# A change to a kernel

A Trainium2 kernel in raw Bass. Each change is traced through the code before it is run; then its result is given, and at the end why.

## The inputs

From the reference program:

~~~python
kernel_name = 'mk_gnn_resnorm_d4_gnn_r32_4f6c92'
~~~

The reference program's inputs, by name, type and shape:

~~~text
x: float32 [50000, 128]
src: int32 [25000]
dst: int32 [25000]
edge_attr_64: float32 [25000, 64]
L0_gnn_W1: float32 [128, 64]
L0_gnn_al1: float32 [4, 16]
L0_gnn_ar1: float32 [4, 16]
L0_gnn_b1: float32 [64]
L0_gnn_W2: float32 [64, 128]
L0_gnn_al2: float32 [1, 128]
L0_gnn_ar2: float32 [1, 128]
L0_gnn_b2: float32 [128]
L1_gnn_W: float32 [128, 128]
L1_gnn_b: float32 [128]
L2_gnn_W1: float32 [192, 128]
L2_gnn_b1: float32 [128]
L2_gnn_W2: float32 [128, 128]
L2_gnn_b2: float32 [128]
L2_gnn_Wm: float32 [128, 128]
L2_gnn_bm: float32 [128]
L2_gnn_Wx: float32 [128, 128]
L2_gnn_bx: float32 [128]
L2_gnn_Ws: float32 [128, 128]
L2_gnn_bs: float32 [128]
L3_gnn_W: float32 [128, 128]
L3_gnn_att: float32 [1, 256]
L3_gnn_bias: float32 [128]
~~~

## The kernel

This version passes the check below. Parts that the changes do not touch are left out, as marked.

~~~python
from contextlib import ExitStack
import concourse.bass as bass
from concourse import mybir
F32 = mybir.dt.float32
BF16 = mybir.dt.bfloat16
I32 = mybir.dt.int32
U32 = mybir.dt.uint32
U8 = mybir.dt.uint8
ALU = mybir.AluOpType
ACT = mybir.ActivationFunctionType
X = mybir.AxisListType.X
P = 128
N, E, F = 50000, 25000, 128
HEADS, HID = 4, 16
HF = HEADS * HID
FW = HF + HEADS
PW = FW + HEADS
HW = HF + 1
EF = 64
GT = 4
GE = GT * P
NG = -(-E // GE)
NT = NG * GT
# ... lines 24 to 26 left out
RING = 4
# ... lines 28 to 42 left out
def program(nc, x, src, dst, ea, W1, al1, ar1, b1, W2, al2, ar2, b2, L1W, L1b,
            M1, m1, M2, m2, Mm, bm, Mx, bx, Ms, bs, W3, att, b4, out):
    def dram(name, shape, dt=F32):
        return nc.dram_tensor(name, shape, dt, kind="Internal").ap()
    hidden_t = dram("hidden_t", (N, HW))
    x1_t = dram("x1_t", (N, F))
    x3_t = dram("x3_t", (N, F))
# ... lines 50 to 55 left out
    with ExitStack() as ctx:
        def sb(name, shape, dt=F32):
            return ctx.enter_context(nc.sbuf_tensor(name, shape, dt))
# ... lines 59 to 62 left out
        before = sb("before", [P, NQ])
        after = sb("after", [P, NQ])
# ... lines 65 to 86 left out
        b1c = sb("b1c", [HF, 4])
# ... lines 88 to 91 left out
        hcol = sb("hcol", [HF, P])
        hconst = sb("hconst", [P, DK, HW])
# ... lines 94 to 110 left out
        endd = sb("endd", [P, 2])
        cont = sb("cont", [P, EP], U8)
        idx = sb("idx", [P, 4, NT + 8], I32)
# ... lines 114 to 120 stand in the diff
            return big[:, start * GE:start * GE + n]
        bload = part(0, 2 * F).rearrange("p (n f) -> p n f", f=F)
        alb = part(1, 2 * F).rearrange("p (n f) -> p n f", f=F)
        e_src, e_dst, e_prev, e_next = (part(2 + n, CH).bitcast(I32) for n in range(4))
# ... lines 125 to 134 left out
        ring = sb("ring", [P, RING, 2, GT, F])
        ringf = ring[:, :, :, :, :].rearrange("p r a t f -> p r a (t f)")
        outr = sb("outr", [P, RING, GT, F])
        outf = outr[:, :, :, :].rearrange("p r t f -> p r (t f)")
# ... lines 139 to 151 left out
        wide = [blocks[n].rearrange("p (h c) -> p h c", h=HEADS) for n in (0, 1, 2, 9, 4, 5, 6)]
# ... lines 153 to 173 left out
        alpha = sb("alpha", [P, NT, HEADS])
        own = sb("own", [P, NT])
        carry = sb("carry", [P, 4, HEADS])
# ... lines 177 to 184 left out
        def S(name):
            return sem_of(shared(name)[0])
        SHARED = {
            "in": (4, {"a": 2 * GT * 16, "c": GT * 16, "e": GT * 16, "g": GT * 16}),
# ... lines 189 to 195 stand in the diff
            "z": (1, {"d": 1, "e": 1, "f": 1, "h": 1}),
            "din": (4, {"n": 32, "m": 32}),
            "var": (1, {"d": 1, "e": 1, "f": 1, "h": 1}),
# ... lines 199 to 205 left out
        def shared(name):
            tag, _, kind = name.partition("_")
            slot = kind[-1] if kind[-1:].isdigit() else ""
            kind = kind[:-1] if slot else kind
# ... lines 210 to 216 stand in the diff
                    return "g_" + kind + slot, start
                start += per * uses
        def wait(eng, name, n):
            sem_name, start = shared(name)
            eng.wait_ge(sem_of(sem_name), n + start)
            if eng is nc.sync and not isinstance(n, int):
                pause(eng)
        def pause(eng):
            eng.sem_inc(idle, 1)
        phases = {}
        def arrive(eng):
            phases[eng] = phases.get(eng, 0) + 1
            eng.drain().then_inc(phase, 1)
        def barrier(eng):
            arrive(eng)
            eng.wait_ge(phase, 5 * phases[eng])
        def groups(eng, step):
            for j in range(RING):
                step(0, j)
            with eng.Fori(1, BODIES) as i:
                for j in range(RING):
                    step(i, j)
            step(BODIES, 0)
        def pipeline(eng, stages, between=()):
            least, most = min(lag for lag, _ in stages), max(lag for lag, _ in stages)
            def fixed(g):
                for lag, stage in stages:
                    if 0 <= g - lag < NG:
                        stage((g - lag) // RING, (g - lag) % RING)
            for g in range(least, RING):
                fixed(g)
            parts = max(len(between), 1)
            for n in range(parts):
                with eng.Fori(1 + (BODIES - 1) * n // parts, 1 + (BODIES - 1) * (n + 1) // parts) as i:
                    for j in range(RING):
                        for lag, stage in stages:
                            stage(i + (j - lag) // RING, (j - lag) % RING)
                if between:
                    between[n]()
            for g in range(NG - 1, NG + most):
                fixed(g)
        def count(eng, name, i, j, lag=0, per=1):
# ... lines 259 to 261 left out
            wait(eng, name, n * per)
        def slot_done(eng, name, i, j, per, lag=0):
# ... lines 264 to 266 left out
            wait(eng, f"{name}{j}", n * per)
        class Chain:
            def __init__(self, eng, name):
                self.eng, self.sem, self.n, self.base, self.per = eng, S(name), 0, 0, None
# ... lines 271 to 281 left out
            def hold(self):
                self.eng.wait_ge(self.sem, self.base + self.n)
# ... lines 284 to 286 left out
        def four(g):
            return bass.ds(g * GT, GT)
# ... lines 289 to 294 left out
        def prep_sync(sp):
# ... lines 296 to 322 left out
            for to, frm in edges:
                sp.dma_start(to, frm).then_inc(S("edges"), 16)
            for to, frm in loads:
                sp.dma_start(to, frm).then_inc(w, 16)
# ... lines 327 to 345 left out
        def prep_tensor(pe):
# ... lines 347 to 356 left out
            for m in range(6):
                if m % 2 == 0 and m:
                    pe.wait_ge(S("torow"), m)
# ... lines 360 to 363 left out
            pe.wait_ge(S("torow"), 6)
# ... lines 365 to 381 left out
            nc.tensor.matmul(bank[4][:, 0:HW], hcol[:], W2x[:, 0:HW], start=True, stop=True).then_inc(S("hrow0"), 1)
        rowsrc = [cv[:, 0, :], cv[:, 2, :], cv[:, 3, :], cv[:, 4, :], last, cv[:, 5, :]]
        raw4 = [msg[:, 0, n, :] for n in range(4)]
        def prep_vector(v):
# ... lines 386 to 411 left out
            for to, frm in ((penf, keepf), (penb, keepb), (headp, head), (tailp, tail)):
                c.do(v.tensor_scalar(to[:], frm[:], -1.0, BIG, ALU.add, ALU.mult))
# ... lines 414 to 437 left out
            for m in range(6):
                v.wait_ge(S("rowps"), m + 1)
                to = idx[:, m, GT:GT + NT] if m < 4 else (lastR if m == 4 else invR)[:, :]
                to = to.rearrange("p (q r) -> p r q", r=2)
# ... lines 442 to 448 stand in the diff
            for n, to in ((0, W1x[:, HF:FW]), (1, W1r[:])):
                c.link(v.tensor_tensor(tmpw[:, 0:HF], W1x[:, 0:HF], alb[:, 0, n * HF:(n + 1) * HF], ALU.mult))
                c.link(v.tensor_reduce(to, tmpw[:, 0:HF].rearrange("p (h d) -> p h d", h=HEADS), X, ALU.add))
            c.do(v.tensor_copy(W2x[:, 0:HF], ident[0:HF, 0:HF]))
            for n in range(2):
                c.link(v.tensor_tensor(tmpw[0:HF, :], W2_s[0:HF, :], hT[0:HF, 0, n, 0:F], ALU.mult))
                c.link(v.tensor_reduce(W2x[:, HF + n:HF + n + 1], tmpw[0:HF, :], X, ALU.add))
# ... lines 456 to 489 left out
            v.tensor_scalar(hcol[:], ones[0:HF, :], b1c[:, 3:4], None, ALU.mult).then_inc(S("hcol"), 1)
            v.wait_ge(S("hrow0"), 1)
            for n in range(DK):
                c.do(v.tensor_copy(hconst[:, n, :], bank[4][:, 0:HW]))
            c.hold()
        def prep_scalar(a):
# ... lines 496 to 528 stand in the diff
                s = j % 2
                count(v, tag + "_z", i, j)
                for k in range(GT):
                    ins = v.bn_stats(stats[:, k, :], z[:, s, k, :])
                ins.then_inc(S(tag + "_bn"), 1)
            return stage
        def norm_var(v, tag):
            def stage(i, j):
                count(v, tag + "_bn", i, j)
                pause(v)
# ... lines 539 to 542 left out
        def norm_rate(v, tag):
            def stage(i, j):
                count(v, tag + "_sd", i, j)
                count(v, tag + "_row", i, j, 2)
                v.reciprocal(rn[:, j % 2, :, 0], sd[:, 0:GT]).then_inc(S(tag + "_rc"), 1)
            return stage
# ... lines 549 to 555 left out
        def norm_mask(v):
            def stage(i, j):
                s = j % 2
                count(v, "e_rm", i, j)
                v.tensor_tensor(rn[:, s], rn[:, s], lastR[:, four(RING * i + j)].unsqueeze(2).to_broadcast([P, GT, 2]),
# ... lines 561 to 571 left out
        def softmax_tensor(pe, turn, nh, lg, work, spread):
            ee, fs, bs_ = work[3], work[4], work[5]
            fm, bm_ = work[1], work[2]
            if spread is not None:
                kind = spread[0]
# ... lines 577 to 607 left out
        def softmax_vector(v, turn, nh, work, spread, guard, to):
# ... lines 609 to 620 left out
            if spread is not None:
                kind = spread[0]
# ... lines 623 to 696 left out
        def is_last(i):
            return isinstance(i, int) and i == BODIES
        def dense_load(sp, tag, i, j):
            if not is_last(i):
                sp.dma_start(xin[j], xmain[:, bass.ds((RING * i + j) * DK, DK), :]).then_inc(S(f"{tag}_din{j}"), 32)
# ... lines 702 to 710 left out
        def stat_turn(i, j):
            wait(nc.tensor, f"n_din{j}", 32 * (i + 1))
# ... lines 713 to 728 left out
        def statistics(v):
            def stage(i, j):
                s = j % 2
                cols = bass.ds((RING * i + j) * DK, DK)
                wait(v, f"n_din{j}", 32 * (i + 1))
                count(v, "n_moments", i, j, 1)
                for k in range(DK):
                    ins = v.bn_stats(stats[:, k, :], xin[j][:, k, :])
                ins.then_inc(S("n_seen"), 1)
                count(v, "n_cross", i, j, 2)
                for k in range(DP, DK):
                    for n in range(4):
                        at = (k - DP) * 4 + n
                        ins = v.tensor_tensor_reduce(waste[at // DK][:, at % DK, :], xin[j][:, k, :], biasc[:, n, :],
                                                     1.0 / F, 0.0, ALU.mult, ALU.add, dotv[:, s, k - DP, n:n + 1])
                ins.then_inc(S("n_dotv"), 1)
                count(v, "n_dmm", i, j)
                pause(v)
                v.tensor_copy(cross[:, bass.ds((RING * i + j) * DK, DP), :],
                              bank[4 + s][:, 0:4 * DP].rearrange("p (k n) -> p k n", n=4)).then_inc(S("n_dots"), 1)
                count(v, "n_dotv", i, j)
                pause(v)
                v.tensor_copy(cross[:, bass.ds((RING * i + j) * DK + DP, DK - DP), :], dotv[:, s]) \
                    .then_inc(S("n_cross"), 1)
                count(v, "n_seen", i, j)
                count(v, "n_stat", i, j, 2)
                pause(v)
                for k in range(DK):
                    ins = v.bn_aggr(mv[:, s, k, :], stats[:, k, :])
                ins.then_inc(S("n_moments"), 1)
                count(v, "n_moments", i, j)
                pause(v)
                v.tensor_copy(stat[:, cols, :], mv[:, s]).then_inc(S("n_stat"), 1)
            return stage
        def rates_vector(v):
            c = Chain(v, "rates_dve")
            var, w, r, root = temps
            def layer(n):
                def step():
                    c.hold()
                    c.link(v.scalar_tensor_tensor(var, cross[:, :, n], 2.0, w if n else stat[:, :, 1],
                                                  ALU.mult, ALU.add))
                    v.tensor_scalar(var, var, BB[:, 5 * n:5 * n + 1], None, ALU.add).then_inc(S("rates_var"), 1)
                    v.wait_ge(S("rates_root"), n + 1)
                    here = (rates[:, 0, :], r, rates[:, 3, :], rate4)[n]
                    c.link(v.reciprocal(here, rates[:, 2, :] if n == 1 else root))
                    for m in range(n + 1, 4):
                        c.do(v.scalar_tensor_tensor(cross[:, :, m], cross[:, :, m], BB[:, 4 * n + m:4 * n + m + 1],
                                                    here, ALU.add, ALU.mult))
                    if n < 3:
                        c.link(v.tensor_tensor(w, here, here, ALU.mult))
                        c.do(v.tensor_tensor(w, w, var, ALU.mult))
                    if n == 0:
                        c.do(v.scalar_tensor_tensor(rates[:, 1, :], stat[:, :, 0], -1.0, here, ALU.mult, ALU.mult))
                    if n == 2:
                        c.do(v.tensor_tensor(here, here, r, ALU.mult))
                    c.hold()
                return step
            return [layer(n) for n in range(4)]
        def rates_scalar(a):
            var, root = temps[0], temps[3]
            def layer(n):
                def step():
                    a.wait_ge(S("rates_var"), n + 1)
                    if n == 2:
                        a.wait_ge(S("rates_root"), 2)
                    nc.scalar.activation(rates[:, 2, :] if n == 1 else root, var, ACT.Sqrt, bias=epsc[:]) \
                        .then_inc(S("rates_root"), 1)
# ... lines 797 to 803 left out
        def last_sync(sp, tag):
            def load(i, j):
                count(sp, tag + "_y", i, j, RING)
                main, tail_too = last_columns(x3_t, i, j, tag)
                done = S(f"{tag}_in{j}")
                if tail_too:
                    sp.dma_start(ring[:, j, 1, 0:DTAIL, :], main).then_inc(done, 16)
                    sp.dma_start(ring[0:NTAIL, j, 1, DTAIL, :], x3_t[NJ * P:N, :]).then_inc(done, 16)
                else:
                    sp.dma_start(ring[:, j, 1, :, :], main).then_inc(done, 32)
            def store(i, j):
                count(sp, tag + "_y", i, j)
                main, tail_too = last_columns(out, i, j, tag)
                done = S(f"{tag}_out{j}")
                if tail_too:
                    sp.dma_start(main, y4[j][:, 0:DTAIL, :]).then_inc(done, 16)
                    sp.dma_start(out[NJ * P:N, :], y4[j][0:NTAIL, DTAIL, :]).then_inc(done, 16)
                else:
                    sp.dma_start(main, y4[j]).then_inc(done, 32)
            return load, store
        def last_ended(sp, tag):
            for j in range(RING):
                wait(sp, f"{tag}_out{j}", 32 * (BODIES + (j == 0)))
        def last_sum(v, tag):
            def stage(i, j):
                count(v, tag + "_y", i, j, RING)
                pause(v)
                start = (RING * i + j) * DH + (NG * DH if tag == "q" else 0)
                v.tensor_copy(rate[:, j, 0, 0:DH], rate4[:, bass.ds(start, DH)]).then_inc(S(tag + "_rate"), 1)
                wait(v, f"{tag}_in{j}", 32 * (i + 1))
                v.tensor_tensor(ring[:, j, 1], ring[:, j, 1], biasc[:, 3:4, :].to_broadcast([P, DH, F]), ALU.add) \
                    .then_inc(S(tag + "_s"), 1)
            return stage
        def last_rows(a, tag):
            def stage(i, j):
# ... lines 839 to 841 left out
                for k in range(DH):
                    ins = nc.scalar.activation(y4[j][:, k, :], ring[:, j, 1, k, :], ACT.Copy,
                                               scale=rate[:, j, 0, k:k + 1])
                ins.then_inc(S(tag + "_y"), 1)
            return stage
        def a_pool(pool):
# ... lines 848 to 858 stand in the diff
                if not is_last(i):
                    sp.dma_start(main[:, bass.ds((RING * i + j) * DK, DK), :], hconst[:]).then_inc(S("hfill"), 16)
                else:
                    sp.dma_start(main[:, NJ - DLAST:NJ, :], hconst[:, 0:DLAST, :]).then_inc(S("hfill"), 16)
                    sp.dma_start(hidden_t[NJ * P:N, :], hconst[0:NTAIL, 0, :]).then_inc(S("hfill"), 16)
            pipeline(sp, [(0, stat_load(sp)), (1, fill)])
            sp.wait_ge(S("cont_in"), 16)
            sp.wait_ge(S("hfill"), 16 * (NG + 1))
        def a_tensor(pe):
            def turn(i, j):
                wait(pe, f"a_in{j}", (i + 1) * 2 * GT * 16)
                count(pe, "a_xT", i, j, 1)
                for n in range(2):
                    for c in range(GT):
                        ins = nc.tensor.transpose(bank[2 + n][:, c * P:(c + 1) * P], ring[:, j, n, c, :], ident[:])
# ... lines 874 to 883 left out
            pipeline(pe, [(-1, stat_turn), (0, turn), (-1, stat_products), (0, project)])
        def a_scalar(a):
            def columns(i, j):
                s = j % 2
                slot_done(a, "a_in", i, j, 2 * GT * 16)
                a.dma_start(edge_row(xd_e, RING * i + j), ringf[:, j, 1, :]).then_inc(S(f"a_out{j}"), 16)
                count(a, "a_tr", i, j)
                count(a, "a_mm", i, j, 2)
                for n in range(2):
                    ins = nc.scalar.activation(xT[:, s, n, :], bank[2 + n][:], ACT.Copy)
                ins.then_inc(S("a_xT"), 1)
            def feats(i, j):
                s = j % 2
                count(a, "a_mm", i, j)
                pause(a)
                o = bank[6 + s][:, 0:GT * PW].rearrange("p (c f) -> p c f", f=PW)
                nc.scalar.activation(feat[:, four(RING * i + j), :], o[:, :, 0:FW], ACT.Copy)
                nc.scalar.activation(alpha[:, four(RING * i + j), :], o[:, :, FW:PW], ACT.Copy) \
                    .then_inc(S("a_feat"), 1)
            pipeline(a, [(-1, stat_columns), (0, columns), (0, feats)])
# ... lines 904 to 913 stand in the diff
            return t[bass.ds(g, 1)].rearrange("a p f -> (a p) f")
        def weigh(v, i, j, frm, width, heads, rev=False):
            s = j % 2
            g = RING * i + j
            if rev:
                g = NG - 1 - g
            if frm is None:
                slot_done(v, "h_xs", i, j, 16)
                pause(v)
                rowsv = ring[:, j, 0, :, 0:width]
            else:
                rowsv = frm[:, four(g), 0:width]
            o = msg[:, s, :, 0:width]
            if heads > 1:
                d = width // heads
                return v.tensor_tensor(o.rearrange("p t (h d) -> p t h d", h=heads),
                                       rowsv.rearrange("p t (h d) -> p t h d", h=heads),
                                       alpha[:, four(g), 0:heads].unsqueeze(3).to_broadcast([P, GT, heads, d]),
                                       ALU.mult)
            return v.tensor_tensor(o, rowsv, alpha[:, four(g), 0:1].to_broadcast([P, GT, width]), ALU.mult)
        def next_of(i, j):
            return (i, j + 1) if j + 1 < RING else (i + 1, 0)
        def scan_sum(v, tag, i, j, width, src_ap, dst_t, rev=False, op=None, c=None):
            s = j % 2
            g = RING * i + j
            m = cont[0:width, bass.ds(g * GE, GE)]
            o = dst_t[0:width, s, :]
            start = isinstance(i, int) and i == 0 and j == 0
            ini = 0.0 if start else (dst_t[0:width, 1 - s, 0:1] if rev else dst_t[0:width, 1 - s, GE - 1:GE])
            if rev:
                o, src_ap = o[:, ::-1], src_ap[:, ::-1]
            return v.tensor_tensor_scan(o, m, src_ap, ini, ALU.mult, ALU.add)
        def weighing(v, tag, frm, width, heads, rev=False):
            def stage(i, j):
                count(v, tag + "_tr", i, j, 2)
                pause(v)
                weigh(v, i, j, frm, width, heads, rev).then_inc(S(tag + "_msg"), 1)
            return stage
        def scanning(v, tag, width, rev=False):
            def stage(i, j):
                s = j % 2
                count(v, tag + "_tr", i, j)
                if not (isinstance(i, int) and i == 0 and j == 0):
                    count(v, tag + "_scan", i, j, 1)
                count(v, tag + "_mm", i, j, 2)
# ... lines 959 to 982 stand in the diff
                s = j % 2
                count(pe, tag + "_msg", i, j)
                count(pe, tag + "_scan", i, j, 2)
                pause(pe)
                for c in range(GT):
                    ins = nc.tensor.transpose(bank[s][0:width, c * P:(c + 1) * P], msg[:, s, c, 0:width], ident[:])
                ins.then_inc(S(tag + "_tr"), 1)
            return stage
        def b_tensor(pe):
            def project(i, j):
# ... lines 993 to 995 left out
                for c in range(GT):
                    ins = nc.tensor.matmul(bank[2 + s][:, c * (HF + 2):(c + 1) * (HF + 2)],
                                           hT[0:HF, s, 2, c * P:(c + 1) * P], W2x[:], start=True, stop=True)
                ins.then_inc(S("b_mm"), 1)
            pipeline(pe, [(0, turning(pe, "b", HF)), (1, project)])
        def b_scalar(a):
            def expo(i, j):
                s = j % 2
                count(a, "b_min", i, j)
                nc.scalar.activation(hT[0:HF, s, 1, :], hT[0:HF, s, 1, :], ACT.Exp).then_inc(S("b_exp"), 1)
            def rows(i, j):
                s = j % 2
                count(a, "b_mm", i, j)
                slot_done(a, "b_sc", i, j, GT * 16, 1)
                ps = bank[2 + s][:, 0:GT * (HF + 2)].rearrange("p (c f) -> p c f", f=HF + 2)
                nc.scalar.activation(outr[:, j, :, 0:HW], ps[:, :, 0:HW], ACT.Copy).then_inc(S("b_row"), 1)
                nc.scalar.activation(own[:, four(RING * i + j)], ps[:, :, HW], ACT.Copy).then_inc(S("b_er"), 1)
            pipeline(a, [(0, expo), (1, rows)], rates_scalar(a))
# ... lines 1014 to 1037 stand in the diff
                v.tensor_copy(rate[:, j], rates[:, :, bass.ds((RING * i + j) * DK, DK)]).then_inc(S("m_rate"), 1)
                wait(v, f"m_din{j}", 32 * (i + 1))
                v.tensor_tensor(xin[j], xin[j], spread_bias(0), ALU.add).then_inc(S("m_s1"), 1)
            def middle_sum(i, j):
# ... lines 1042 to 1051 left out
            def middle_rows(i, j):
                s = j % 2
                uses = 2 * i + j // 2
                if not (isinstance(uses, int) and uses == 0):
                    wait(v, f"m_y3_out{s}", 32 * uses)
                count(v, "m_s3", i, j)
# ... lines 1058 to 1064 stand in the diff
            def load(i, j):
                count(sp, "m_y1", i, j, RING)
                dense_load(sp, "m", i, j)
            def store(n, name):
                def stage(i, j):
# ... lines 1070 to 1073 left out
                    done = S(f"m_{name}_out{s}")
                    if not is_last(i):
                        sp.dma_start(mains[n][:, bass.ds((RING * i + j) * DK, DK), :], y[n][s]).then_inc(done, 32)
                    else:
                        sp.dma_start(mains[n][:, NJ - DLAST:NJ, :], y[n][s][:, 0:DLAST, :]).then_inc(done, 16)
                        sp.dma_start(tables[n][NJ * P:N, :], y[n][s][0:NTAIL, DLAST, :]).then_inc(done, 16)
                return stage
            pipeline(sp, [(0, load), (3, store(0, "y1")), (4, store(1, "y3"))])
            for name in ("y1", "y3"):
                for s in range(2):
                    wait(sp, f"m_{name}_out{s}", 32 * len(range(s, NG, 2)))
        def c_scalar(a):
            def copy(i, j):
                slot_done(a, "c_in", i, j, GT * 16)
                pause(a)
                nc.scalar.activation(feat[:, four(RING * i + j), 0:HF], ring[:, j, 0, :, 0:HF], ACT.Copy)
                nc.scalar.activation(logit[:, four(RING * i + j), 0], ring[:, j, 0, :, HF], ACT.Copy) \
                    .then_inc(S("c_copy"), 1)
            def stored(name, i, j):
                uses = 2 * i + j // 2
                if not (isinstance(uses, int) and uses == 0):
                    wait(a, f"m_{name}_out{j % 2}", 32 * uses)
# ... lines 1096 to 1104 left out
            def middle_rows(i, j):
                stored("y3", i, j)
                count(a, "m_s3", i, j)
                for k in range(DH):
                    ins = nc.scalar.activation(y[1][j % 2][:, k, :], s23[:, k, :], ACT.Copy,
# ... lines 1110 to 1122 stand in the diff
                wait(v, f"{tag}_ld{s}", 16 * (2 * i + j // 2 + 1))
                count(v, tag + "_row", i, j, 2)
                v.tensor_tensor(z[:, s], bank[2 + s][:].rearrange("p (t f) -> p t f", f=F), xload[:, s], ALU.add) \
# ... lines 1126 to 1132 stand in the diff
                s = j % 2
                count(pe, tag + "_scan", i, j)
                count(pe, tag + "_z", i, j, 2)
                if b:
                    nc.tensor.matmul(bank[2 + s][:], ones[0:1, 0:P], brow[:], start=True, stop=False)
                k = width if b else width + 1
# ... lines 1139 to 1142 left out
            if not b:
                wait(pe, tag + "_ones", 1)
            pipeline(pe, [(0, turning(pe, tag, width)), (1, project)])
        def attend_scalar(a, tag, stored):
            def step(i, j):
                s = j % 2
                norm_sqrt(a, tag, i, j)
                if stored:
                    last_rows(a, "p")(i, j)
                count(a, tag + "_st", i, j)
                slot_done(a, tag + "_sc", i, j, GT * 16, 1)
                if stored:
# ... lines 1155 to 1167 stand in the diff
            def load(i, j):
                s = j % 2
                g = RING * i + j
                count(sp, tag + used, i, j, 2)
                sp.dma_start(xloadf[:, s, :], edge_row(table, NG - 1 - g if rev else g)) \
                    .then_inc(S(f"{tag}_ld{s}"), 16)
            def rows(i, j):
                g = RING * i + j
                count(sp, tag + "_msg", i, j, RING)
                sp.dma_start(ringf[:, j, 0, :], edge_row(more, NG - 1 - g if rev else g)) \
                    .then_inc(S(f"{tag}_xs{j}"), 16)
            def store(i, j):
                g = RING * i + j
                count(sp, tag + "_row", i, j)
                sp.dma_start(edge_row(to, NG - 1 - g if rev else g), outf[:, j, :]).then_inc(S(f"{tag}_out{j}"), 16)
            if more is None:
                last_load, last_store = last_sync(sp, last)
                pipeline(sp, [(0, load), (0, last_load), (3, last_store), (3, store)])
                last_ended(sp, last)
            else:
                pipeline(sp, [(-1, rows), (1, load)])
            if to is not None:
                for j in range(RING):
                    wait(sp, f"{tag}_out{j}", 16 * (BODIES + (j == 0)))
# ... lines 1192 to 1201 stand in the diff
                slot_done(pe, "e_in", i, j, GT * 16)
                count(pe, "e_scan", i, j, 2)
                for c in range(GT):
                    ins = nc.tensor.transpose(bank[s][:, c * P:(c + 1) * P], ring[:, j, 0, c, :], ident[:])
                ins.then_inc(S("e_tr"), 1)
            def project(i, j):
# ... lines 1208 to 1211 left out
                    ins = nc.tensor.matmul(bank[2 + s][:, c * F:(c + 1) * F], G[:, s, c * P:(c + 1) * P], L1T[:],
                                           start=True, stop=True)
# ... lines 1214 to 1223 stand in the diff
                count(v, "e_mm", i, j)
                wait(v, f"e_ld{s}", 16 * (2 * i + j // 2 + 1))
                count(v, "e_row", i, j, 2)
                for k in range(GT):
                    ins = v.scalar_tensor_tensor(z[:, s, k, :], bank[2 + s][:, k * F:(k + 1) * F],
                                                 invR[:, bass.ds(g * GT + k, 1)], xload[:, s, k, :],
                                                 ALU.mult, ALU.add)
                ins.then_inc(S("e_zp"), 1)
            def add_bias(i, j):
                s = j % 2
# ... lines 1234 to 1240 stand in the diff
            def step(i, j):
                s = j % 2
                norm_sqrt(a, "e", i, j)
                last_rows(a, "q")(i, j)
                count(a, "e_st", i, j)
                slot_done(a, "e_out", i, j, 16, 1)
                norm_apply(z[:, s], outr[:, j], rn[:, s]).then_inc(S("e_row"), 1)
            groups(a, step)
        eaR = ring[:, 0:2, 1, :, 0:EF]
        def f_sync(sp):
# ... lines 1251 to 1253 left out
            def load(i, j):
                s = j % 2
                g = NG - 1 - (RING * i + j)
                count(sp, "f_tr", i, j, 2)
                sp.dma_start(ring[:, s, 0].rearrange("p t f -> p (t f)"), edge_row(x2_e, g)) \
                    .then_inc(S(f"f_x{s}"), 16)
                if isinstance(i, int) and i == 0 and j == 0:
                    full = (E - (NG - 1) * GE) // P
                    base = (NG - 1) * GE
                    wait(sp, "f_pad", 1)
# ... lines 1264 to 1267 left out
                else:
                    sp.dma_start(eaR[:, s], ea[bass.ds(g * GE, GE), :].rearrange("(c p) f -> p c f", p=P)) \
# ... lines 1270 to 1275 left out
            for j in range(RING):
                wait(sp, f"f_out{j}", 16 * (BODIES + (j == 0)))
        def f_tensor(pe):
            def turn(i, j):
                s = j % 2
                uses = 2 * i + j // 2 + 1
                wait(pe, f"f_x{s}", 16 * uses)
                wait(pe, f"f_ea{s}", 32 * uses)
# ... lines 1284 to 1322 left out
        def f_scalar(a):
# ... lines 1324 to 1338 left out
            def means(i, j):
                s = j % 2
                g = NG - 1 - (RING * i + j)
                count(a, "f_back", i, j)
                count(a, "f_z", i, j, 2)
                pause(a)
                for c in range(GT):
                    ins = nc.scalar.activation(zA[:, s, c, :], bank[6][:, c * F:(c + 1) * F], ACT.Copy,
                                               scale=invR[:, bass.ds(g * GT + c, 1)])
                ins.then_inc(S("f_zA"), 1)
            def columns(i, j):
                s = j % 2
                count(a, "f_mm2", i, j)
                count(a, "f_back", i, j, 2)
                nc.scalar.activation(aT[:, s, :], bank[4][:], ACT.Copy).then_inc(S("f_aT"), 1)
            def root(i, j):
                norm_sqrt(a, "f", i, j)
            def apply(i, j):
                s = j % 2
                count(a, "f_st", i, j)
                slot_done(a, "f_sc", i, j, GT * 16, 1)
                slot_done(a, "f_out", i, j, 16, 1)
                norm_apply(z[:, s], outr[:, j], rn[:, s]).then_inc(S("f_row"), 1)
# ... lines 1362 to 1371 stand in the diff
                start = isinstance(i, int) and i == 0 and j == 0
                if start:
# ... lines 1374 to 1378 left out
                m = cont[:, bass.ds((RING * i + j) * GE, GE)]
# ... lines 1380 to 1382 left out
            def penalty(i, j):
                m = cont[:, bass.ds((RING * i + j) * GE, GE)]
                count(v, "f_max", i, j, 2)
                pause(v)
                v.tensor_scalar(neg[:, j % 2, :], m, -1.0, -FAR, ALU.add, ALU.mult).then_inc(S("f_neg"), 1)
            def totals(i, j):
                s = j % 2
                start = isinstance(i, int) and i == 0 and j == 0
# ... lines 1391 to 1401 left out
            def columns(i, j):
                s = j % 2
                count(v, "f_mm2", i, j)
                count(v, "f_back", i, j, 2)
                v.scalar_tensor_tensor(bT2[:, s, :], bank[5][:], m3c[:], X2T[:, j, :], ALU.add, ALU.add) \
                    .then_inc(S("f_bT"), 1)
            def residual(i, j):
# ... lines 1409 to 1414 left out
            pipeline(v, [(3, scale), (-1, spread), (0, penalty), (0, totals), (2, residual), (2, norm_stats(v, "f")),
                         (2, norm_var(v, "f")), (1, columns)])
        def g_pool(pool):
# ... lines 1418 to 1436 stand in the diff
                    for k in range(GT):
                        frm = ring[:, j, 0, k, :] if n else xload[:, s, k, :]
                        c.do(v.tensor_tensor_reduce(msg[:, n, k, :], frm, attb[:, n, :], 1.0, 0.0, ALU.mult, ALU.add,
                                                    dots[:, k, n:n + 1]))
                c.hold()
                pause(v)
                v.tensor_copy(own[:, four(g)], dots[:, 0:GT, 0])
                v.tensor_copy(logit[:, four(g), 0], dots[:, 0:GT, 1]).then_inc(S("g_dot"), 1)
                count(v, "g_dot", i, j)
            groups(v, step)
        def g_sync(sp):
# ... lines 1448 to 1452 left out
            def step(i, j):
                if not is_last(i):
                    load(*next_of(i, j))
                slot_done(sp, "g_in", i, j, GT * 16)
                sp.dma_start(edge_row(xs_e, RING * i + j), ringf[:, j, 0, :]).then_inc(S(f"g_out{j}"), 16)
            groups(sp, step)
            for j in range(RING):
                wait(sp, f"g_out{j}", 16 * (BODIES + (j == 0)))
# ... lines 1461 to 1481 left out
            barrier(sp)
        @block.gpsimd
        def _(pool):
            prep_pool(pool)
            arrive(pool)
            a_pool(pool)
            barrier(pool)
            b_pool(pool)
            barrier(pool)
# ... lines 1491 to 1505 stand in the diff
            prep_tensor(pe)
            barrier(pe)
            a_tensor(pe)
            barrier(pe)
            softmax_tensor(pe, 0, HEADS, feat[:, :, HF:FW], wide, None)
# ... lines 1511 to 1515 left out
            attend_tensor(pe, "d", HF, W2_s, 0)
# ... lines 1517 to 1526 left out
        def _(a):
# ... lines 1528 to 1531 left out
            softmax_scalar(a, 0, HEADS, wide)
# ... lines 1533 to 1549 left out
        def _(v):
# ... lines 1551 to 1554 left out
            softmax_vector(v, 0, HEADS, wide, None, None, alpha[:, :, 0:HEADS])
            b_vector(v)
            barrier(v)
            c_vector(v)
# ... lines 1559 to 1565 stand in the diff
            f_vector(v)
            barrier(v)
# ... lines 1568 to 1574 stand in the diff
        'L2_gnn_b2', 'L2_gnn_Wm', 'L2_gnn_bm', 'L2_gnn_Wx', 'L2_gnn_bx', 'L2_gnn_Ws', 'L2_gnn_bs', 'L3_gnn_W',
        'L3_gnn_att', 'L3_gnn_bias']
def kernel(**inputs):
# ... lines 1578 to 1583 left out
    for name in _INS:
        a = _np.ascontiguousarray(inputs[name])
        arrays[f"in_{name}_dram"] = a
        args.append(nc.dram_tensor(f"in_{name}_dram", a.shape, _mybir.dt.from_np(a.dtype), kind="ExternalInput").ap())
    args.append(nc.dram_tensor("out_0_dram", (N, F), _mybir.dt.float32, kind="ExternalOutput").ap())
# ... lines 1589 to 1591 left out
~~~

## The check

Each version is built for the chip and then run in the instruction-level simulator with its race detector on. The run must end, and the outputs must be finite and agree with the reference within bounds. A version can fail by a data race, a semaphore race, a deadlock, NaN or inf, wrong values, a read of memory that it has not written, or a refusal by the build. The simulator fills memory that was never written with NaN and refuses most reads of bytes that still belong to an earlier tile.

## Change 1, to the kernel above

~~~diff
--- before.py
+++ after.py
@@ -114,7 +114,6 @@
         SRC, DST, LAST, FIRST = range(4)
         lastR = sb("lastR", [P, NT])
         invR = sb("invR", [P, NT])
-        ixr = sb("ixr", [P, RING, 2, GT], I32)
         big = sb("big", [P, NT * FW + 2 * GE])
         feat = big[:, 0:NT * FW].rearrange("p (t f) -> p t f", f=FW)
         def part(start, n):
@@ -189,7 +188,6 @@
             "out": (4, {"a": 16, "d": 16, "e": 16, "f": 16, "g": 16}),
             "sc": (4, {"b": GT * 16, "d": GT * 16, "f": GT * 16, "h": GT * 16}),
             "ld": (2, {"d": 16, "e": 16, "g": 16, "h": 16}),
-            "ix": (1, {"a": 2, "b": 1, "c": 1, "d": 1, "e": 1, "f": 1, "g": 1, "h": 1}),
             "tr": (1, {"a": 1, "b": 1, "d": 1, "e": 1, "f": 1, "h": 1}),
             "scan": (1, {"b": 1, "d": 1, "e": 1, "h": 1}),
             "mm": (1, {"a": 1, "b": 1, "d": 1, "e": 1, "h": 1}),
@@ -210,7 +208,7 @@
             ways, users = SHARED.get(kind, (0, {}))
             if tag not in users or bool(slot) != (ways > 1):
                 return name, 0
-            uses = len(range(int(slot), NG, ways)) if slot else NG + (kind == "ix")
+            uses = len(range(int(slot), NG, ways)) if slot else NG
             start = 0
             for t, per in users.items():
                 if t == tag:
@@ -442,7 +440,6 @@
                 v.tensor_copy(to, bank[m % 2][:, 0:2 * P].rearrange("p (r q) -> p r q", r=2)[:, :, 0:NQ]) \
                     .then_inc(S("torow"), 1)
             v.wait_ge(S("torow"), 6)
-            index_first(v, "a_ix", (SRC, DST))
             v.memset(ones[:], 1.0)
             v.memset(epsc[:], EPS)
             v.wait_ge(S("weights"), 16 * LOADS)
@@ -496,33 +493,18 @@
             a.wait_ge(S("b1min"), 1)
             nc.scalar.activation(b1c[:, 3:4], b1c[:, 1:2], ACT.Exp).then_inc(S("b1exp"), 1)
         LOADS = 26
-        def index_columns(v, name, kinds, gathered, per, i, j, rev=False):
-            s = (j + 2) % RING
-            uses = i if j < 2 else i + 1
-            if not (isinstance(uses, int) and uses == 0):
-                wait(v, f"{gathered}{s}", uses * per)
-                pause(v)
-            g = RING * i + j + 2
-            if rev:
-                g = NG - 1 - g
-            for n, kind in enumerate(kinds):
-                v.tensor_copy(ixr[:, s, n, :], idx[:, kind, four(g + 1)]).then_inc(S(name), 1)
-        def index_first(v, name, kinds, rev=False):
-            for s in range(2):
-                g = NG - 1 - s if rev else s
-                for n, kind in enumerate(kinds):
-                    v.tensor_copy(ixr[:, s, n, :], idx[:, kind, four(g + 1)]).then_inc(S(name), 1)
-        def indices(eng, name, kinds, i, j):
-            wait(eng, name, (RING * i + j + 1) * kinds)
-        def gather(pool, to, table, s, n, done):
+        def at_tiles(step):
+            for g in range(NG):
+                step(g // RING, g % RING)
+        def gather(pool, to, table, kind, g, done):
             for c in range(GT):
                 nc.gpsimd.indirect_dma_start(
-                    to(c), None, table, bass.IndirectOffsetOnAxis(ap=ixr[:, s, n, c:c + 1].bitcast(U32), axis=0)
+                    to(c), None, table, bass.IndirectOffsetOnAxis(ap=idx[:, kind, (g + 1) * GT + c:(g + 1) * GT + c + 1].bitcast(U32), axis=0)
                 ).then_inc(done, 16)
-        def scatter(pool, frm, table, s, n, done):
+        def scatter(pool, frm, table, kind, g, done):
             for c in range(GT):
                 nc.gpsimd.indirect_dma_start(
-                    table, bass.IndirectOffsetOnAxis(ap=ixr[:, s, n, c:c + 1].bitcast(U32), axis=0), frm(c), None,
+                    table, bass.IndirectOffsetOnAxis(ap=idx[:, kind, (g + 1) * GT + c:(g + 1) * GT + c + 1].bitcast(U32), axis=0), frm(c), None,
                     bounds_check=N - 1, oob_is_err=False).then_inc(done, 16)
         def norm_stats(v, tag):
             def stage(i, j):
@@ -848,11 +830,9 @@
             def step(i, j):
                 count(pool, "a_tr", i, j, RING)
                 slot_done(pool, "a_out", i, j, 16, 1)
-                indices(pool, "a_ix", 2, i, j)
-                pause(pool)
-                gather(pool, lambda c: ring[:, j, 0, c, :], x, j, 0, S(f"a_in{j}"))
-                gather(pool, lambda c: ring[:, j, 1, c, :], x, j, 1, S(f"a_in{j}"))
-            groups(pool, step)
+                gather(pool, lambda c: ring[:, j, 0, c, :], x, SRC, RING * i + j, S(f"a_in{j}"))
+                gather(pool, lambda c: ring[:, j, 1, c, :], x, DST, RING * i + j, S(f"a_in{j}"))
+            at_tiles(step)
         def a_sync(sp):
             main = hidden_t[0:NJ * P, :].rearrange("(p j) f -> p j f", p=P)
             def fill(i, j):
@@ -904,10 +884,7 @@
             for j in range(RING):
                 wait(a, f"a_out{j}", 16 * (BODIES + (j == 0)))
         def a_vector(v):
-            def columns(i, j):
-                if not is_last(i):
-                    index_columns(v, "a_ix", (SRC, DST), "a_in", 2 * GT * 16, i, j)
-            pipeline(v, [(0, columns), (0, statistics(v))])
+            pipeline(v, [(0, statistics(v))])
             wait(v, "a_feat", NG)
             v.tensor_tensor(feat[:, :, HF:FW], feat[:, :, HF:FW], alpha[:], ALU.add)
         def edge_row(t, g):
@@ -959,24 +936,19 @@
                 scan_sum(v, tag, i, j, width, bank[s][0:width, :], G, rev).then_inc(S(tag + "_scan"), 1)
             return stage
         def b_vector(v):
-            index_first(v, "b_ix", (LAST,))
             def split(i, j):
                 s = j % 2
                 count(v, "b_scan", i, j)
                 v.tensor_scalar(hT[0:HF, s, 0, :], G[0:HF, s, :], b1c[:, 0:1], 0.0, ALU.add, ALU.max)
                 v.tensor_scalar(hT[0:HF, s, 1, :], G[0:HF, s, :], b1c[:, 0:1], 0.0, ALU.add, ALU.min) \
                     .then_inc(S("b_min"), 1)
-            def columns(i, j):
-                if not is_last(i):
-                    index_columns(v, "b_ix", (LAST,), "b_sc", GT * 16, i, j)
             def join(i, j):
                 s = j % 2
                 count(v, "b_mm", i, j, 2)
                 count(v, "b_exp", i, j)
                 v.scalar_tensor_tensor(hT[0:HF, s, 2, :], hT[0:HF, s, 1, :], -1.0, hT[0:HF, s, 0, :],
                                        ALU.add, ALU.add).then_inc(S("b_h"), 1)
-            pipeline(v, [(-1, weighing(v, "b", feat, HF, HEADS)), (1, join), (0, scanning(v, "b", HF)), (0, split),
-                         (2, columns)],
+            pipeline(v, [(-1, weighing(v, "b", feat, HF, HEADS)), (1, join), (0, scanning(v, "b", HF)), (0, split)],
                      rates_vector(v))
         def turning(pe, tag, width):
             def stage(i, j):
@@ -1014,24 +986,16 @@
         def b_pool(pool):
             def step(i, j):
                 count(pool, "b_row", i, j)
-                indices(pool, "b_ix", 1, i, j)
-                pause(pool)
-                scatter(pool, lambda c: outr[:, j, c, 0:HW], hidden_t, j, 0, S(f"b_sc{j}"))
-            groups(pool, step)
+                scatter(pool, lambda c: outr[:, j, c, 0:HW], hidden_t, LAST, RING * i + j, S(f"b_sc{j}"))
+            at_tiles(step)
             for j in range(RING):
                 wait(pool, f"b_sc{j}", GT * 16 * (BODIES + (j == 0)))
         def c_pool(pool):
             def step(i, j):
                 count(pool, "c_copy", i, j, RING)
-                indices(pool, "c_ix", 1, i, j)
-                pause(pool)
-                gather(pool, lambda c: ring[:, j, 0, c, 0:HW], hidden_t, j, 0, S(f"c_in{j}"))
-            groups(pool, step)
+                gather(pool, lambda c: ring[:, j, 0, c, 0:HW], hidden_t, SRC, RING * i + j, S(f"c_in{j}"))
+            at_tiles(step)
         def c_vector(v):
-            index_first(v, "c_ix", (SRC,))
-            def columns(i, j):
-                if not is_last(i):
-                    index_columns(v, "c_ix", (SRC,), "c_in", GT * 16, i, j)
             def first_sum(i, j):
                 count(v, "m_y3", i, j, RING)
                 pause(v)
@@ -1058,7 +1022,7 @@
                 v.tensor_tensor(y[1][s][:, DH:DK, :], s23[:, DH:DK, :],
                                 rate[:, j, 3, DH:DK].unsqueeze(2).to_broadcast([P, DK - DH, F]), ALU.mult) \
                     .then_inc(S("m_y3b"), 1)
-            pipeline(v, [(0, columns), (1, middle_sum), (-1, first_sum), (1, middle_rows)])
+            pipeline(v, [(1, middle_sum), (-1, first_sum), (1, middle_rows)])
         def spread_bias(n):
             return biasc[:, n:n + 1, :].to_broadcast([P, DK, F])
         def c_sync(sp):
@@ -1110,13 +1074,9 @@
                                                scale=rate[:, j, 3, k:k + 1])
                 ins.then_inc(S("m_y3"), 1)
             pipeline(a, [(0, first_rows), (0, copy), (1, middle_rows)])
-        def attend_vector(v, tag, frm, width, kind, rev):
-            index_first(v, tag + "_ix", (kind,), rev)
+        def attend_vector(v, tag, frm, width, rev):
             if width < P:
                 v.memset(G[width:width + 1, :, :], 1.0).then_inc(S(tag + "_ones"), 1)
-            def columns(i, j):
-                if not is_last(i):
-                    index_columns(v, tag + "_ix", (kind,), tag + "_sc", GT * 16, i, j, rev)
             def residual(i, j):
                 s = j % 2
                 count(v, tag + "_mm", i, j)
@@ -1126,7 +1086,7 @@
                     .then_inc(S(tag + "_z"), 1)
             pipeline(v, [(0, scanning(v, tag, width, rev)), (2, norm_rate(v, tag)),
                          (-1, weighing(v, tag, frm, width, 1, rev)), (2, norm_shift(v, tag)), (1, residual),
-                         (2, columns), (1, norm_stats(v, tag))] +
+                         (1, norm_stats(v, tag))] +
                      ([(0, last_sum(v, "p"))] if tag == "d" else []) + [(1, norm_var(v, tag))])
         def attend_tensor(pe, tag, width, W, b):
             def project(i, j):
@@ -1155,13 +1115,12 @@
                     slot_done(a, tag + "_out", i, j, 16, 1)
                 norm_apply(z[:, s], outr[:, j], rn[:, s]).then_inc(S(tag + "_row"), 1)
             groups(a, step)
-        def attend_pool(pool, tag, table):
+        def attend_pool(pool, tag, table, kind, rev):
             def step(i, j):
+                g = RING * i + j
                 count(pool, tag + "_row", i, j)
-                indices(pool, tag + "_ix", 1, i, j)
-                pause(pool)
-                scatter(pool, lambda c: outr[:, j, c, :], table, j, 0, S(f"{tag}_sc{j}"))
-            groups(pool, step)
+                scatter(pool, lambda c: outr[:, j, c, :], table, kind, NG - 1 - g if rev else g, S(f"{tag}_sc{j}"))
+            at_tiles(step)
             for j in range(RING):
                 wait(pool, f"{tag}_sc{j}", GT * 16 * (BODIES + (j == 0)))
         def linear_sync(sp, tag, table, to, rev, used, more=None, last=None):
@@ -1192,10 +1151,8 @@
         def e_pool(pool):
             def step(i, j):
                 count(pool, "e_tr", i, j, RING)
-                indices(pool, "e_ix", 1, i, j)
-                pause(pool)
-                gather(pool, lambda c: ring[:, j, 0, c, :], x1_t, j, 0, S(f"e_in{j}"))
-            groups(pool, step)
+                gather(pool, lambda c: ring[:, j, 0, c, :], x1_t, SRC, RING * i + j, S(f"e_in{j}"))
+            at_tiles(step)
         def e_tensor(pe):
             def turn(i, j):
                 s = j % 2
@@ -1214,10 +1171,6 @@
                 ins.then_inc(S("e_mm"), 1)
             pipeline(pe, [(0, turn), (1, project)])
         def e_vector(v):
-            index_first(v, "e_ix", (SRC,))
-            def columns(i, j):
-                if not is_last(i):
-                    index_columns(v, "e_ix", (SRC,), "e_in", GT * 16, i, j)
             def residual(i, j):
                 s = j % 2
                 g = RING * i + j
@@ -1234,7 +1187,7 @@
                 count(v, "e_zp", i, j)
                 v.tensor_tensor(z[:, s], z[:, s], bias[:, 1:2, :].to_broadcast([P, GT, F]), ALU.add) \
                     .then_inc(S("e_z"), 1)
-            pipeline(v, [(0, columns), (0, scanning(v, "e", P)), (2, norm_rate(v, "e")), (1, residual),
+            pipeline(v, [(0, scanning(v, "e", P)), (2, norm_rate(v, "e")), (1, residual),
                          (2, norm_shift(v, "e", True)), (1, add_bias), (2, norm_mask(v)), (1, norm_stats(v, "e")),
                          (0, last_sum(v, "q")), (1, norm_var(v, "e"))])
         def e_scalar(a):
@@ -1362,10 +1315,7 @@
             pipeline(a, [(0, relu), (-1, edges), (3, apply), (0, message), (2, means), (1, columns), (2, root)])
         def f_vector(v):
             v.memset(eaR[:, 0], 0.0).then_inc(S("f_pad"), 1)
-            index_first(v, "f_ix", (FIRST,), True)
             def scale(i, j):
-                if not is_last(i):
-                    index_columns(v, "f_ix", (FIRST,), "f_sc", GT * 16, i, j, True)
                 norm_rate(v, "f")(i, j)
                 norm_shift(v, "f")(i, j)
             def spread(i, j):
@@ -1418,19 +1368,14 @@
             def step(i, j):
                 slot_done(pool, "g_out", i, j, 16, 1)
                 count(pool, "g_dot", i, j, RING)
-                indices(pool, "g_ix", 1, i, j)
-                pause(pool)
-                gather(pool, lambda c: ring[:, j, 0, c, :], x3_t, j, 0, S(f"g_in{j}"))
-            groups(pool, step)
+                gather(pool, lambda c: ring[:, j, 0, c, :], x3_t, SRC, RING * i + j, S(f"g_in{j}"))
+            at_tiles(step)
         def g_vector(v):
             c = Chain(v, "g_dve")
-            index_first(v, "g_ix", (SRC,))
             def step(i, j):
                 s = j % 2
                 g = RING * i + j
                 c.at(i, j)
-                if not is_last(i):
-                    index_columns(v, "g_ix", (SRC,), "g_in", GT * 16, i, j)
                 wait(v, f"g_ld{s}", 16 * (2 * i + j // 2 + 1))
                 slot_done(v, "g_in", i, j, GT * 16)
                 for n in range(2):
@@ -1491,15 +1436,15 @@
             c_pool(pool)
             barrier(pool)
             barrier(pool)
-            attend_pool(pool, "d", x1_t)
+            attend_pool(pool, "d", x1_t, LAST, False)
             barrier(pool)
             e_pool(pool)
             barrier(pool)
-            attend_pool(pool, "f", x3_t)
+            attend_pool(pool, "f", x3_t, FIRST, True)
             barrier(pool)
             g_pool(pool)
             barrier(pool)
-            attend_pool(pool, "h", out)
+            attend_pool(pool, "h", out, FIRST, True)
             barrier(pool)
         @block.tensor
         def _(pe):
@@ -1559,7 +1504,7 @@
             barrier(v)
             softmax_vector(v, 1, 1, slim, (last,), None, alpha[:, :, 0:1])
             barrier(v)
-            attend_vector(v, "d", feat, HF, LAST, False)
+            attend_vector(v, "d", feat, HF, False)
             barrier(v)
             e_vector(v)
             barrier(v)
@@ -1568,7 +1513,7 @@
             g_vector(v)
             barrier(v)
             softmax_vector(v, 2, 1, slim, (first,), 1e-16, alpha[:, :, 0:1])
-            attend_vector(v, "h", None, P, FIRST, True)
+            attend_vector(v, "h", None, P, True)
             barrier(v)
 _INS = ['x', 'src', 'dst', 'edge_attr_64', 'L0_gnn_W1', 'L0_gnn_al1', 'L0_gnn_ar1', 'L0_gnn_b1', 'L0_gnn_W2',
         'L0_gnn_al2', 'L0_gnn_ar2', 'L0_gnn_b2', 'L1_gnn_W', 'L1_gnn_b', 'L2_gnn_W1', 'L2_gnn_b1', 'L2_gnn_W2',
~~~

### Trace

1. The diff, in order.
 - SBUF: `ixr` [P, RING, 2, GT] is deleted.
 - `SHARED`: the `"ix"` row is deleted, and the `+ (kind == "ix")` term with it.
 - `prep_vector`: `index_first(v, "a_ix", (SRC, DST))` is deleted after `v.wait_ge(S("torow"), 6)`.
 - Helpers: `index_columns`, `index_first` and `indices` go. `at_tiles` is new. `gather` and `scatter` read `idx[:, kind, (g+1)*GT+c]` directly.
 - `a_pool`, `b_pool`, `c_pool`, `attend_pool`, `e_pool`, `g_pool`: `indices` and `pause` are removed, and `groups` becomes `at_tiles`.
 - `a_vector` to `g_vector` and `attend_vector`: the `columns` stages and first copies are removed. Signatures lose `kind`.
 - The calls of `attend_pool` gain kind and direction.

2. Shapes and trip counts. NG = ceil(25000/512) = 49 and NT = 196. `groups` runs j = 0..3 with i = 0, then the loop bodies, then `step(BODIES, 0)`, which is tile 48, so BODIES = 12. `at_tiles` calls `step(0,0)`, `step(0,1)`, up to `step(12,0)`: the same 49 tiles, all with Python integers. Is the last index in range? For g = 48, c = 3 the column is 49·4+3 = 199, and `idx` has NT+8 = 204 columns. For g = 0 the column is 4, which is where `idx[:, m, GT:GT + NT]` starts. The old copy used `four(g + 1)`, columns 4(g+1) to 4(g+1)+3. The columns are the same.

3. Kinds and directions. `SRC, DST, LAST, FIRST = range(4)`. Old phase d used LAST forward; the new call is `"d", x1_t, LAST, False`. Old f used `index_first(v, "f_ix", (FIRST,), True)`; new f is FIRST, True, so tile 0 uses 48 and tile 48 uses 0. Phase h matches in the same way. Phases b (LAST) and c, e, g (SRC) match, and a keeps SRC into ring slot 0 and DST into slot 1. No value changes through the mapping.

4. Operand legality. The offset operand was `ixr[:, s, n, c:c+1].bitcast(U32)`, a [128,1] int32 SBUF column. It is now a [128,1] int32 column of `idx`, 4-byte aligned. The DMA page of the Trainium skill puts indirect DMAs on GPSIMD, and that is still the issuer.

5. Semaphores on the slots. `a_in{j}` gains 2·4·16 = 128 per tile, as `"a": 2 * GT * 16` says; `b_sc{j}` gains 64. With `"ix"` gone, does any `shared` start move? `start` accumulates within one kind only, so `in`, `sc` and `tr` keep their starts. `grep`-style reading of the printed lines finds no remaining `_ix` user. The final `wait(pool, f"b_sc{j}", GT*16*(BODIES+(j==0)))` is 13·64 for slot 0 and 12·64 for the others, agreeing with 13 and 12 uses.

6. Pipelines without `columns`. Phase a: least = most = 0, so tiles 0..3 are fixed, the bodies do 4..47, and `range(48, 49)` does 48. Phase b: most falls from 2 to 1 and the tail is g = 48, 49; `join` with lag 1 gets tile 48 at g = 49. Phase c has lags -1 and 1, and phases d, e, f keep stages at lag 2 or 3. Every remaining tile is done.

7. Waits lost on Vector. `index_columns` waited on `{gathered}{s}` before overwriting an `ixr` slot. Was that wait also guarding another Vector access? In a, `statistics` reads `xin[j]` under its own `n_din` wait. In b, `outr` is written by ScalarE, which has `slot_done(a, "b_sc", i, j, GT * 16, 1)`. In g, `slot_done(v, "g_in", i, j, GT * 16)` stays before the reads of `ring`. Nothing printed leans on the lost wait, since `idx` is read-only after prep.

8. Waits lost on Pool, later phases. `b_pool` follows `barrier(pool)`; `barrier` is `arrive` plus `eng.wait_ge(phase, 5 * phases[eng])`. Vector's prep writes to `idx` precede its own arrival, which goes through `eng.drain()`. So c, d, e, f, g and h read an `idx` ordered by at least one full barrier. In h the scatter also waits on `h_row`. These close.

9. Phase a is different. The Pool block reads:
 `prep_pool(pool)`, `arrive(pool)`, `a_pool(pool)`, `barrier(pool)`.
 There is an `arrive`, not a `barrier`, between prep and a. `arrive` only drains Pool and increments `phase`; it never waits for Vector. PE, by contrast, runs `prep_tensor(pe)`, `barrier(pe)`, `a_tensor(pe)`. What then orders Pool's first read of `idx` after Vector's write?

10. The writer: `to = idx[:, m, GT:GT + NT] if m < 4 ...`, then `v.tensor_copy(to, bank[m % 2]...).then_inc(S("torow"), 1)`, after `v.wait_ge(S("rowps"), m + 1)`. It needs PE transposes of rows made from edge data brought in by DMA, so it comes well into prep. SRC is finished only when `torow` has counted it.

11. The reader before the change: `indices(pool, "a_ix", 2, i, j)` waited for `a_ix` ≥ 2 at tile 0. Vector incremented `a_ix` in `index_first`, placed after `v.wait_ge(S("torow"), 6)`. That chain was idx written, torow 6, copy to `ixr`, a_ix, gather. Both its copy and its wait are deleted.

12. The remaining waits of `a_pool`, by hand. Tile 0: `count(pool, "a_tr", i, j, RING)` asks for the value RING tiles back, and no such tile exists. `slot_done(pool, "a_out", i, j, 16, 1)` with lag 1 asks for the previous use of slot 0, and there is none. The bodies of `count` and `slot_done` are left out, but a lag reaching before tile 0 can demand nothing positive, or tile 0 could never start. Tiles 1, 2, 3 are alike. Tile 4 needs tile 0's `a_tr`, which PE gives only after its barrier, so tiles 4..48 are ordered behind prep, a middle tile such as 24 and the last included.

13. So the first four tiles, 4·8 = 32 indirect DMAs, read `idx[:, 0, 4..19]` and `idx[:, 1, 4..19]` with no printed edge from Vector's `tensor_copy`. Could `prep_pool` wait on `torow`? Its body is left out; the diff adds nothing to it. The printed consumers of `torow` are PE and Vector, and the old ordering was carried by `a_ix`. The architecture page of the Trainium skill says engines have their own streams and synchronise only through semaphores, so program position supplies no order.

14. What shows first? If Pool arrives early, the offsets are whatever `idx` holds: NaN-filled words, or a cleared value if some unprinted memset covers `idx`. In every such schedule the access conflicts with Vector's unordered write, which the race detector is there to report.

15. Weighing. Mapping, counts, shapes and later phases hold. The surviving fault is the missing order between the prep writes of `idx` and the gathers of phase a's first four tiles. An unordered read and write of SBUF is the likeliest report; a garbage offset is the second candidate. An unseen wait in `prep_pool` is the only route to a pass. The forecast is a data race.

Verdict before the run: it fails with a data race (chance of passing: 20 in 100).

### Result

The version failed with a data race.

~~~text
RaceCondition: Single-core race (core 0)
READ(idx) without proper synchronization with prior op WRITE(idx) which is DVE instruction #6, but this READ is only synchronized with DVE instructions through #0.
Prior Instruction I-10206 : DVE Memset out=[dt.int32@idx_set:[[816, 128], [1, 816]]] mode=Const constant=0  update:S[prep_dve]++1
Current Instruction I-1232 :  PL DMACopy out=[dt.float32@ring_set:[[4096, 128], [1, 128]]] in=[dt.float32@in_x_dram_set:[[128, 50000], [1, 128]], dt.uint32@idx_set+4:[[816, 128], [1, 1]], R[Pool_last_index_1230]] queue=qPoolDynamic mode=Copy oob_is_err=True cce_op=AluOpType.bypass single_packet=False ant_dge_precooked=False  update:S[g_in0]+=16
~~~

## Trying a fix

Steps 9 to 13 found this fault. Pool's I-1232, incrementing `g_in0`, reads `idx`, while DVE memset #6 is unordered and Pool is synchronized with DVE only through #0. Pool needs all prep finished; `barrier(pool)` also restores tiles 2 and 3's former ordering, which a `torow` wait alone would leave out.

~~~diff
--- before.py
+++ after.py
@@ -1429,5 +1429,5 @@
         def _(pool):
             prep_pool(pool)
-            arrive(pool)
+            barrier(pool)
             a_pool(pool)
             barrier(pool)
~~~

The barrier holds Pool until `phase` reaches 5, after Vector's drained arrival, so the memset and all copies into `idx` precede the first gather. It makes the same single increment as `arrive`, so later counts stand. The risks are a left-out prep step that needs a phase a gather, giving a deadlock, or another ordering that the deleted Vector copies carried. Both look small, since the tensor queue already uses this barrier. Chance of passing: 85 in 100.

The patched version passed the check.

The run confirms the cause, with no chip run. The barrier cures the fault but over-orders. "Pool needs all prep finished" asks more than this fault does: of `idx`, phase a reads only SRC and DST, copied once `torow` is 2, so a wait for that count before `a_pool` would order these reads behind those writes. Whether the gathers need more, such as order on the `ring` slots that they write, rests on left-out lines. Tiles 2 and 3's former ordering presumes a Vector barrier in left-out lines. The barrier also holds tiles 0 and 1 behind the part of prep that follows the deleted `index_first`, which their `a_ix` wait did not do.

## Why change 1 failed

The deciding rule comes from the architecture page of the Trainium skill: engines run their own streams and meet only through semaphores. Before the change, `indices(pool, "a_ix", 2, i, j)` protected the gathers' offset reads, then made from `ixr`: for tiles 0 and 1 Vector raised `a_ix` in `prep_vector` after `v.wait_ge(S("torow"), 6)`, and for tiles 2 and 3 later in its queue, in `a_vector`. By that rule a chip could be harmed too, since Pool could gather rows of `x` by cleared or stale indices.

The trace in hindsight. The forecast was right, by the right cause. Steps 9 to 13 decided it. Step 1 summarises too widely: `f_vector` and `g_vector` called `index_columns` inside `scale` and `step` rather than in a `columns` stage (`f_vector` keeps its own `columns`), phase a's first copy stood in `prep_vector`, and of the vector functions only `attend_vector` lost `kind` from its signature. Recounted: 49 tiles, columns 4 to 199 of 204, 32 unguarded gathers by the trace's reading, of which the message names one, `a_ix` ≥ 2 at tile 0.

Step 14 raised "some unprinted memset covers `idx`" only as a possibility; the message shows such a write, and it is the one named, rather than the copies quoted in step 10. Steps 12 and 13 rested on left-out bodies of `count`, `slot_done` and `prep_pool`; the result settles that none of them orders this gather behind that write. Step 7's "`idx` is read-only after prep" rests on left-out lines too. The patched version passed, so the check found no further fault with the barrier in place; a barrier this wide could also cover another missing order between prep and the first gathers.

To carry over. When a staging copy and its semaphore are removed so that another engine reads the source buffer directly, check what orders the source's own writes before that engine's first read. An arrival that increments without waiting gives no such order.
